# Loading and transposing the key projection weight at kernel start, and the semaphore list

A Trainium2 kernel in raw Bass, reviewed for correctness before it was run.

## The reference

~~~python
import numpy as np
import jax
import jax.numpy as jnp
def _softmax(x, axis=-1):
    return jax.nn.softmax(x, axis=axis)
def _gelu(x):
    return jax.nn.gelu(x, approximate=True)
def _silu(x):
    return jax.nn.silu(x)
def _sigmoid(x):
    return jax.nn.sigmoid(x)
def _layernorm(x, axis=-1, eps=1e-05):
    m = jnp.mean(x, axis=axis, keepdims=True)
    v = jnp.var(x, axis=axis, keepdims=True)
    return (x - m) / jnp.sqrt(v + eps)
def _scatter_add(tgt, idx, src, axis=0):
    return tgt.at[idx].add(src)
def _segment_sum(src, seg, n):
    return jax.ops.segment_sum(src, seg, n)
kernel_name = 'mk_perceiver_d1_seqx_r2_bdd742'
def setup_inputs(seed: int=0):
    np.random.seed(seed)
    _w = jnp.asarray
    def _rec_inputs():
        import jax
        import jax.numpy as jnp
        _rk = jax.random.key(seed)
        x = -0.0002928 + 1 * jax.random.normal(jax.random.fold_in(_rk, 1), (32, 32, 512), jnp.float32)
        _lenS = 32 - jax.random.randint(jax.random.fold_in(_rk, 7), (32,), 0, max(1, 32 // 4) + 1, jnp.int32)
        _lenS2 = 257 - jax.random.randint(jax.random.fold_in(_rk, 8), (32,), 0, max(1, 257 // 4) + 1, jnp.int32)
        _ctx_1024P = jax.random.normal(jax.random.fold_in(_rk, 11), (32, 16, 512), jnp.float32)
        _ctx_1024c = jax.random.dirichlet(jax.random.fold_in(_rk, 511), 0.3 * jnp.ones((16,), jnp.float32), (32, 257))
        _ctx_1024t = jnp.einsum('bsk,bkd->bsd', _ctx_1024c, _ctx_1024P)
        _ctx_1024t = _ctx_1024t * jax.lax.rsqrt(jnp.mean(jnp.square(_ctx_1024t)) + 1e-12) * 0.953939
        ctx_1024 = -1.39393e-06 + 0.999914 * (_ctx_1024t + 0.3 * jax.random.normal(jax.random.fold_in(_rk, 611), (32, 257, 512), jnp.float32))
        _validS = jnp.arange(32)[None, :] < _lenS[:, None]
        _validS2 = jnp.arange(257)[None, :] < _lenS2[:, None]
        _causal = jnp.tril(jnp.ones((32, 32), dtype=bool))
        mask_Bx1xSxS2_bf1 = jnp.ones((32, 1, 32, 257), dtype=bool)
        return (x, ctx_1024, mask_Bx1xSxS2_bf1)
    x, ctx_1024, mask_Bx1xSxS2_bf1 = _rec_inputs()
    def _L0_xattn_setup():
        import jax, jax.numpy as jnp
        import numpy as np
        D_MODEL = 512
        N_HEADS = 16
        HEAD_DIM = D_MODEL // N_HEADS
        MAX_LEN = 1024
        MAX_REL = MAX_LEN - 1
        def _relative_bias(rel_emb, tgt_len, src_len):
            rel_pos = jnp.arange(tgt_len)[:, None] - jnp.arange(src_len)[None, :]
            rel_pos = jnp.clip(rel_pos, -MAX_REL, MAX_REL) + MAX_REL
            bias = rel_emb[rel_pos]
            return jnp.transpose(bias, (2, 0, 1))[None]
        key = jax.random.key(seed)
        ks = jax.random.split(key, 12)
        B, T, S = (2, 1024, 1024)
        s = 1.0 / np.sqrt(D_MODEL)
        inp = {'query': jax.random.normal(ks[0], (B, T, D_MODEL), jnp.float32), 'key': jax.random.normal(ks[1], (B, S, D_MODEL), jnp.float32), 'value': jax.random.normal(ks[2], (B, S, D_MODEL), jnp.float32), 'attn_mask': jnp.ones((B, 1, T, S), dtype=bool), 'Wq': jax.random.normal(ks[3], (D_MODEL, D_MODEL), jnp.float32) * s, 'bq': jnp.zeros((D_MODEL,), jnp.float32), 'Wk': jax.random.normal(ks[4], (D_MODEL, D_MODEL), jnp.float32) * s, 'bk': jnp.zeros((D_MODEL,), jnp.float32), 'Wv': jax.random.normal(ks[5], (D_MODEL, D_MODEL), jnp.float32) * s, 'bv': jnp.zeros((D_MODEL,), jnp.float32), 'Wo': jax.random.normal(ks[6], (D_MODEL, D_MODEL), jnp.float32) * s, 'bo': jnp.zeros((D_MODEL,), jnp.float32), 'rel_emb': jax.random.normal(ks[7], (2 * MAX_REL + 1, N_HEADS), jnp.float32) * 0.02}
        return inp
    _L0_xattn_all = _L0_xattn_setup()
    _L0_xattn_in = {k: v for k, v in _L0_xattn_all.items() if k in ('Wq', 'bq', 'Wk', 'bk', 'Wv', 'bv', 'Wo', 'bo', 'rel_emb')}
    del _L0_xattn_all
    def _L0_attn_setup():
        import jax, jax.numpy as jnp
        import numpy as np
        import math
        T, N, D, H = (1024, 2, 512, 16)
        HD = D // H
        key = jax.random.key(seed)
        k1, k2, k3, k4, k5 = jax.random.split(key, 5)
        scale = 0.02
        return {'x': jax.random.normal(k1, (T, N, D), dtype=jnp.float32), 'q_weight': jax.random.normal(k2, (D, H, HD), dtype=jnp.float32) * scale, 'v_weight': jax.random.normal(k3, (D, H, HD), dtype=jnp.float32) * scale, 'out_w': jax.random.normal(k4, (D, D), dtype=jnp.float32) * scale, 'out_b': jax.random.normal(k5, (D,), dtype=jnp.float32) * scale}
    _L0_attn_all = _L0_attn_setup()
    _L0_attn_in = {k: v for k, v in _L0_attn_all.items() if k in ('q_weight', 'v_weight', 'out_w', 'out_b')}
    del _L0_attn_all
    def _L0_ffn_setup():
        import jax, jax.numpy as jnp
        import numpy as np
        DIM = 512
        HIDDEN = 1536
        SCALE = 1.0 / 127.0
        def _dequant(w_int, dtype):
            return w_int.astype(dtype) * jnp.asarray(SCALE, dtype)
        key = jax.random.key(seed)
        k_x, k_g, k_u, k_d = jax.random.split(key, 4)
        x = jax.random.normal(k_x, (4, 1024, DIM), dtype=jnp.float32)
        w_gate = jax.random.randint(k_g, (HIDDEN, DIM), -127, 128, dtype=jnp.int32)
        w_up = jax.random.randint(k_u, (HIDDEN, DIM), -127, 128, dtype=jnp.int32)
        w_down = jax.random.randint(k_d, (DIM, HIDDEN), -127, 128, dtype=jnp.int32)
        return {'x': x, 'w_gate': w_gate, 'w_up': w_up, 'w_down': w_down}
    _L0_ffn_all = _L0_ffn_setup()
    _L0_ffn_in = {k: v for k, v in _L0_ffn_all.items() if k in ('w_gate', 'w_up', 'w_down')}
    del _L0_ffn_all
    return {'x': x, 'ctx_1024': ctx_1024, 'mask_Bx1xSxS2_bf1': mask_Bx1xSxS2_bf1, 'L0_xattn_Wq': _L0_xattn_in['Wq'], 'L0_xattn_bq': _L0_xattn_in['bq'], 'L0_xattn_Wk': _L0_xattn_in['Wk'], 'L0_xattn_bk': _L0_xattn_in['bk'], 'L0_xattn_Wv': _L0_xattn_in['Wv'], 'L0_xattn_bv': _L0_xattn_in['bv'], 'L0_xattn_Wo': _L0_xattn_in['Wo'], 'L0_xattn_bo': _L0_xattn_in['bo'], 'L0_xattn_rel_emb': _L0_xattn_in['rel_emb'], 'L0_attn_q_weight': _L0_attn_in['q_weight'], 'L0_attn_v_weight': _L0_attn_in['v_weight'], 'L0_attn_out_w': _L0_attn_in['out_w'], 'L0_attn_out_b': _L0_attn_in['out_b'], 'L0_ffn_w_gate': _L0_ffn_in['w_gate'], 'L0_ffn_w_up': _L0_ffn_in['w_up'], 'L0_ffn_w_down': _L0_ffn_in['w_down']}
def reference(x, ctx_1024, mask_Bx1xSxS2_bf1, L0_xattn_Wq, L0_xattn_bq, L0_xattn_Wk, L0_xattn_bk, L0_xattn_Wv, L0_xattn_bv, L0_xattn_Wo, L0_xattn_bo, L0_xattn_rel_emb, L0_attn_q_weight, L0_attn_v_weight, L0_attn_out_w, L0_attn_out_b, L0_ffn_w_gate, L0_ffn_w_up, L0_ffn_w_down):
    import jax
    import jax.numpy as jnp
    def _L0_xattn_ref(query, key, value, attn_mask, Wq, bq, Wk, bk, Wv, bv, Wo, bo, rel_emb):
        import jax, jax.numpy as jnp
        import numpy as np
        D_MODEL = 512
        N_HEADS = 16
        HEAD_DIM = D_MODEL // N_HEADS
        MAX_LEN = 1024
        MAX_REL = MAX_LEN - 1
        def _relative_bias(rel_emb, tgt_len, src_len):
            rel_pos = jnp.arange(tgt_len)[:, None] - jnp.arange(src_len)[None, :]
            rel_pos = jnp.clip(rel_pos, -MAX_REL, MAX_REL) + MAX_REL
            bias = rel_emb[rel_pos]
            return jnp.transpose(bias, (2, 0, 1))[None]
        B, T, _ = query.shape
        S = key.shape[1]
        scale = HEAD_DIM ** (-0.5)
        q = (query @ Wq.T + bq).reshape(B, T, N_HEADS, HEAD_DIM).transpose(0, 2, 1, 3)
        k = (key @ Wk.T + bk).reshape(B, S, N_HEADS, HEAD_DIM).transpose(0, 2, 1, 3)
        v = (value @ Wv.T + bv).reshape(B, S, N_HEADS, HEAD_DIM).transpose(0, 2, 1, 3)
        scores = jnp.einsum('bhtd,bhsd->bhts', q, k) * scale
        scores = scores + _relative_bias(rel_emb, T, S)
        scores = jnp.where(attn_mask, scores, -jnp.inf)
        weights = jax.nn.softmax(scores, axis=-1)
        out = jnp.einsum('bhts,bhsd->bhtd', weights, v)
        out = out.transpose(0, 2, 1, 3).reshape(B, T, D_MODEL)
        return out @ Wo.T + bo
    def _L0_attn_ref(x, q_weight, v_weight, out_w, out_b):
        import jax, jax.numpy as jnp
        import numpy as np
        import math
        T, N, D, H = (1024, 2, 512, 16)
        HD = D // H
        head_dim = q_weight.shape[-1]
        inv_sqrt_d = 1.0 / math.sqrt(head_dim)
        q = jnp.einsum('tbm,mhd->tbhd', x, q_weight)
        q_sq = jnp.einsum('tbhd,tbhd->tbh', q, q)
        squared_dist = q_sq[:, None] + q_sq[None, :] - 2.0 * jnp.einsum('tbhd,sbhd->tsbh', q, q)
        attn_logits = -squared_dist * inv_sqrt_d
        attn_weights = jax.nn.softmax(attn_logits, axis=1)
        A = jnp.einsum('mhd,nhd->hmn', q_weight, q_weight) * inv_sqrt_d
        XA = jnp.einsum('tbm,hmn->tbhn', x, A)
        PXA = jnp.einsum('tsbh,sbhm->tbhm', attn_weights, XA)
        PXAV = jnp.einsum('tbhm,mhd->tbhd', PXA, v_weight).reshape(x.shape[0], x.shape[1], -1)
        return PXAV @ out_w.T + out_b
    def _L0_ffn_ref(x, w_gate, w_up, w_down):
        import jax, jax.numpy as jnp
        import numpy as np
        DIM = 512
        HIDDEN = 1536
        SCALE = 1.0 / 127.0
        def _dequant(w_int, dtype):
            return w_int.astype(dtype) * jnp.asarray(SCALE, dtype)
        wg = _dequant(w_gate, x.dtype)
        wu = _dequant(w_up, x.dtype)
        wd = _dequant(w_down, x.dtype)
        gate = jnp.einsum('bsd,hd->bsh', x, wg)
        up = jnp.einsum('bsd,hd->bsh', x, wu)
        h = jax.nn.silu(gate) * up
        return jnp.einsum('bsh,dh->bsd', h, wd)
    x = x + _L0_xattn_ref(_layernorm(x, axis=-1), ctx_1024, ctx_1024, mask_Bx1xSxS2_bf1, L0_xattn_Wq, L0_xattn_bq, L0_xattn_Wk, L0_xattn_bk, L0_xattn_Wv, L0_xattn_bv, L0_xattn_Wo, L0_xattn_bo, L0_xattn_rel_emb)
    x = x + _L0_attn_ref(_layernorm(x, axis=-1), L0_attn_q_weight, L0_attn_v_weight, L0_attn_out_w, L0_attn_out_b)
    x = x + _L0_ffn_ref(_layernorm(x, axis=-1), L0_ffn_w_gate, L0_ffn_w_up, L0_ffn_w_down)
    return x
_drawn_inputs = setup_inputs
def setup_inputs(seed=0):
    import zlib
    import numpy as np
    out = dict(_drawn_inputs(seed))
    spreads = {'L0_xattn_bq': (0.0, 0.299),
     'L0_xattn_bk': (0.0, 2.0),
     'L0_xattn_bv': (0.0, 0.1),
     'L0_xattn_bo': (0.0, 0.1)}
    factors = {'L0_xattn_rel_emb': 25.85,
     'L0_attn_q_weight': 8.0,
     'L0_attn_v_weight': 8.0,
     'L0_attn_out_w': 8.0,
     'L0_attn_out_b': 8.0}
    for name, (base, spread) in spreads.items():
        noise = np.random.default_rng([zlib.crc32(name.encode()), seed]).standard_normal(out[name].shape)
        drawn = base * np.exp(spread * noise) if base else spread * noise
        out[name] = jnp.asarray(drawn.astype(out[name].dtype))
    for name, factor in factors.items():
        out[name] = (out[name] * factor).astype(out[name].dtype)
    return out
~~~

## The kernel before

This version passed the check below.

Parts that the change does not touch are left out, as marked.

~~~python
import math
from contextlib import ExitStack
import concourse.bass as bass
from concourse import mybir
ALU = mybir.AluOpType
ACT = mybir.ActivationFunctionType
AX = mybir.AxisListType
F32 = mybir.dt.float32
F32R = mybir.dt.float32r
I32 = mybir.dt.int32
U8 = mybir.dt.uint8
P = 128
BANK = 512
Q32 = 32
HI, LO = 0, 1
PASSES = ((HI, HI), (HI, LO), (LO, HI))
def perceiver_kernel(
    nc, x, ctx_in, mask, wq, bq, wk, bk, wv, bv, wo, bo, rel_emb, q_weight, v_weight, out_w, out_b,
    w_gate, w_up, w_down, out,
):
    NB, T, D = x.shape
    S = ctx_in.shape[1]
    HD = q_weight.shape[2]
    H = q_weight.shape[1]
    HID = w_gate.shape[0]
    DC = D // P
    G = H * HD // P
    HG = P // HD
    TOK = NB * T
    NT = TOK // P
    SF = 2 * P
    SP_ = S + 1
    NPAIR = NB // 2
    NJ = HID // P
    MAX_REL = (rel_emb.shape[0] - 1) // 2
    RL = T + S - 1
    SCALE = float(HD) ** -0.5
    INV = 1.0 / math.sqrt(HD)
    WSCALE = 1.0 / 127.0
    EPS = 1e-5
    WK = HID * D // (NB // 2) // P
    W_EXACT = 256
    assert (T, HD, D, S, NB) == (Q32, Q32, BANK, SF + 1, Q32) and RL <= 288
    RLP = 288
    rel_dram = nc.dram_tensor("rel_scratch", (H, RLP), F32, kind="Internal").ap()
    with ExitStack() as keep:
        def sb(name, shape, dt=F32, stack=keep):
            return stack.enter_context(nc.sbuf_tensor(name, shape, dt))
        def sem(name):
            return keep.enter_context(nc.semaphore(name))
        bank = [keep.enter_context(nc.psum_tensor(f"bank{i}", [P, BANK], F32)) for i in range(8)]
# ... lines 52 to 77 left out
        V = sb("V", [P, 2, 4, D], F32, ph1)
# ... lines 79 to 84 left out
        PT = sb("PT", [P, 2, 2, BANK], F32, ph1)
# ... lines 86 to 97 left out
        rsum = sb("rsum", [P, 2, G], F32, ph1)
        wk_nat = Pn[:].rearrange("p a g s -> p (a g s)")[:, 0:DC * D].rearrange("p (c n) -> p c n", c=DC)
        wv_nat = PT[:].rearrange("p a c s -> p (a c s)")[:, 0:DC * D].rearrange("p (c n) -> p c n", c=DC)
        wq_nat = biasmask[:].rearrange("p a g s -> p (a g s)")[:, 0:DC * D].rearrange("p (c n) -> p c n", c=DC)
        maskf_rel = maskf[:].rearrange("p b s -> p (b s)")[0:H, 0:RLP]
        vt_sb = ctxn[:, 1, 1]
        tkeys_sb = ctxn[:, 1, 2]
        tail_nat = ctxn[:, 1, 0]
        ctailT = ctxT[:, :, :, 0:P]
        ph1.close()
        ph0 = ExitStack()
        sb("over_wkT_to_V", [P, 7 * DC * D], F32, ph0)
        wqT_hi = sb("wqT_hi", [P, DC, D], F32R, ph0)
        xnT = sb("xnT", [P, DC, TOK], F32R, ph0)
        sb("over_relbias_to_kT", [P, 3 * G * S + 2 * DC * BANK + 4 * G * SP_], F32, ph0)
        xnT_lo0 = sb("xnT_lo0", [P, DC, D], F32R, ph0)
        sb("over_Pn", [P, 2 * G * SP_ - DC * D], F32, ph0)
        wqT_lo = sb("wqT_lo", [P, DC, D], F32R, ph0)
        ph0.close()
        wqT = (wqT_hi, wqT_lo)
        xnT_lo = (xnT_lo0, ctxT[:, 1])
        ph2 = ExitStack()
        MBD_TO_ZT = G * P + 2 * G * 4 * P + 2 * D + NT * H + 2 * H + 2 * H * Q32 + 5 * H * Q32 + 3 * H \
            + H * 4 * Q32 + G * P + 816
        vw = sb("vw", [P, DC, D], F32, ph2)
        ow_nat = sb("ow_nat", [P, DC, D], F32, ph2)
        owT = sb("owT", [P, DC, D], F32, ph2)
        w2 = sb("w2", [P, G, D], F32, ph2)
        wo_nat = sb("wo_nat", [P, DC, D], F32, ph2)
        qw = sb("qw", [P, DC, D], F32, ph2)
        woT = sb("woT", [P, DC, D], F32, ph2)
        xh_first = sb("xh_first", [P, 4, D], F32, ph2)
        sb("over_oT", [P, G, TOK], F32, ph2)
        q2T = sb("q2T", [P, G, TOK], F32, ph2)
        q2n = sb("q2n", [P, NT, D], F32, ph2)
        mbd = sb("mbd", [P, G, P], F32, ph2)
        q2bd = sb("q2bd", [P, 2, G, 4, HG, Q32], F32, ph2)
        sq = sb("sq", [P, 2, D], F32, ph2)
        qsq = sb("qsq", [P, NT, H], F32, ph2)
        hqsq = sb("hqsq", [P, 2, H], F32, ph2)
        dq = sb("dq", [P, 2, H, Q32], F32, ph2)
        lg = sb("lg", [P, H, Q32], F32, ph2)
        lg2 = sb("lg2", [P, H, Q32], F32, ph2)
        e2 = sb("e2", [P, H, Q32], F32, ph2)
        p2 = sb("p2", [P, H, Q32], F32, ph2)
        p2T = sb("p2T", [P, H, Q32], F32, ph2)
        m2 = sb("m2", [P, H], F32, ph2)
        s2 = sb("s2", [P, H], F32, ph2)
        rs2 = sb("rs2", [P, H], F32, ph2)
        pbd = sb("pbd", [P, H, 4, Q32], F32, ph2)
        zT = sb("zT", [P, G, P], F32, ph2)
        sb("under_w_saved", [P, 816], F32, ph2)
        w_int = sb("w_int", [P, 2, 3, D], I32, ph2)
        w_f = sb("w_f", [P, 2, 3, D], F32, ph2)
        ph2.close()
        oT2 = oT[:].rearrange("p g t b -> p g (t b)")
        xh = (xh_first, wo_nat)
        ph2q = ExitStack()
        qwp = sb("qwp", [P, 2, DC, D], F32R, ph2q)
        sb("over_owT_to_q2T", [P, 10 * DC * D], F32, ph2q)
        xn2_hi = sb("xn2_hi", [P, 2, DC, BANK], F32R, ph2q)
        sb("over_mbd_to_zT", [P, MBD_TO_ZT], F32, ph2q)
        xn2_lo = sb("xn2_lo", [P, DC, TOK], F32R, ph2q)
        ph2q.close()
        ph3 = ExitStack()
        wT = sb("wT", [P, 2, 3, 2, D], F32R, ph3)
        sb("over_w2", [P, G, D], F32, ph3)
        xn3T = sb("xn3T", [P, 2, DC, TOK], F32R, ph3)
        xh3 = sb("xh3", [P, NT, D], F32, ph3)
        sg = sb("sg", [P, BANK], F32, ph3)
        hf = sb("hf", [P, BANK], F32, ph3)
        hT = sb("hT", [P, 2, 2, BANK], F32R, ph3)
        w_saved = sb("w_saved", [P, NJ, 3, D], F32, ph3)
        ph3.close()
        bc_in = sem("bc_in")
        scan_in, scanned, wtop_made, wtop_filled, wide_made = (
            sem(n) for n in ("scan_in", "scanned", "wtop_made", "wtop_filled", "wide_made"))
        wk_in, wv_in, wq_in, x_in, tail_in, xr_in, bias_in = (
            sem(n) for n in ("wk_in", "wv_in", "wq_in", "x_in", "tail_in", "xr_in", "bias_in"))
        rel_in, rel_out, relb_in = (sem(n) for n in ("rel_in", "rel_out", "relb_in"))
        ctx_in_s = [sem(f"ctx_in{i}") for i in range(2)]
        mask_in = sem("mask_in")
        const_made = sem("const_made")
        passed = sem("passed")
        pool_step = sem("pool_step")
        split_filled, hi_made, lo_made = sem("split_filled"), sem("hi_made"), sem("lo_made")
        wv_filled, wv_hi, wv_lo = sem("wv_filled"), sem("wv_hi"), sem("wv_lo")
        wq_filled, wq_hi, wq_lo = sem("wq_filled"), sem("wq_hi"), sem("wq_lo")
        xt_filled, xt_hi, xt_lo = sem("xt_filled"), sem("xt_hi"), sem("xt_lo")
        q_filled, q_made = sem("q_filled"), sem("q_made")
        vt_filled, vt_made = sem("vt_filled"), sem("vt_made")
        ptdiag_made, tail_filled, otail_made, tail_added = (
            sem(n) for n in ("ptdiag_made", "tail_filled", "otail_made", "tail_added"))
        bq_made = sem("bq_made")
        v_filled, v_made = sem("v_filled"), sem("v_made")
        s_filled, s_biased = sem("s_filled"), sem("s_biased")
        max_made, exp_done, rs_made, norm_done = (
            sem(n) for n in ("max_made", "exp_done", "rs_made", "norm_done"))
        pt_filled, pt_made = sem("pt_filled"), sem("pt_made")
        o_filled, o_moved = sem("o_filled"), sem("o_moved")
        qbd_made, bm_made, ktail_made = sem("qbd_made"), sem("bm_made"), sem("ktail_made")
        ln_step, ln_var, ln_std, xh_made, xh_used = (
            sem(n) for n in ("ln_step", "ln_var", "ln_std", "xh_made", "xh_used"))
        ob_made = sem("ob_made")
        w_b_in = sem("w_b_in")
        w_in2 = sem("w_in2")
        ow_in = sem("ow_in")
        wt_filled, wt_made = sem("wt_filled"), sem("wt_made")
        m_filled, m_made = sem("m_filled"), sem("m_made")
        r1_filled, x1_made = sem("r1_filled"), sem("x1_made")
        xb_made = sem("xb_made")
        x2t_filled, x2t_hi, x2t_lo = sem("x2t_filled"), sem("x2t_hi"), sem("x2t_lo")
        qw_hi, qw_lo = sem("qw_hi"), sem("qw_lo")
        q2_filled, q2_made = sem("q2_filled"), sem("q2_made")
        qn_filled, qn_made = sem("qn_filled"), sem("qn_made")
        dq_made, l_filled, l_read, e2_made, p2T_made, pbd_made = (
            sem(n) for n in ("dq_made", "l_filled", "l_read", "e2_made", "p2T_made", "pbd_made"))
        l2_made = sem("l2_made")
        q2bd_made = sem("q2bd_made")
        sq_read = sem("sq_read")
        z_filled, z_moved = sem("z_filled"), sem("z_moved")
        dve2 = sem("dve2")
        y_filled, x2_made = sem("y_filled"), sem("x2_made")
        x3_filled, x3_hi, x3_lo = sem("x3_filled"), sem("x3_hi"), sem("x3_lo")
        wi_in = [sem(f"wi_in{i}") for i in range(2)]
        wf_made, w_kept = sem("wf_made"), sem("w_kept")
        fw_filled, fw_hi, fw_lo = sem("fw_filled"), sem("fw_hi"), sem("fw_lo")
        g_filled, g_made = sem("g_filled"), sem("g_made")
        u_filled, h_made, h_hi, h_lo = sem("u_filled"), sem("h_made"), sem("h_hi"), sem("h_lo")
        d_done, acc_filled, x3_made = sem("d_done"), sem("acc_filled"), sem("x3_made")
        out_stored = sem("out_stored")
        zero_made = sem("zero_made")
        N0 = DC + 2
        F_CTX0, F_TAIL = DC, 3 * DC
        QN_BANK = (4, 7, 4, 7, 6, 7, 6, 7)
        WV_AFTER = ((0, 1), (2, 3), (), ())
        X2_BANK = (0, 1, 4, 7)
        X3_BANK = ((5, 6, 7, 3), (4, 5, 6, 7))
        O_BANK = (7, 2)
        KEYS_AFTER = (1, 3, 6, 7)
        ORDER = ((0, 0), (1, 0), (0, 1), (1, 1), (0, 2), (0, 3), (1, 2), (1, 3))
        block = keep.enter_context(nc.Block())
        def at(q):
            return F_CTX0 if isinstance(q, int) and q == 0 else N0 + 8 * q
        def wait_alone(eng, s, value):
            eng.wait_ge(s, value)
            eng.sem_inc(passed, 1)
        x_bt = x.rearrange("b t m -> (b t) m").rearrange("(i p) m -> p i m", p=P)
        @block.sync
        def _(sp):
            def w_nat(w):
                return w.rearrange("(c p) n -> p c n", p=P)
            def load_bias(src):
                sp.dma_start(ob_bc[:], src.rearrange("(o n) -> o n", o=1).to_broadcast([P, D])).then_inc(bc_in, 16)
            def load_ctx(q, par):
                for b in range(2):
                    sp.dma_start(ctxn[:, par, 2 * b:2 * b + 2, :],
                                 ctx_in[2 * q + b, 0:SF, :].rearrange("(c p) m -> p c m", p=P)
                                 ).then_inc(ctx_in_s[par], 16)
            def load_mask(q):
                for b in range(2):
                    for h in range(HG):
                        sp.dma_start(masku[h * T:(h + 1) * T, b, :], mask[2 * q + b, 0, :, :]
                                     ).then_inc(mask_in, 16)
            sp.dma_start(wk_nat, w_nat(wk)).then_inc(wk_in, 16)
            load_ctx(0, 0)
            sp.dma_start(wv_nat, w_nat(wv)).then_inc(wv_in, 16)
            sp.dma_start(xres[:], x_bt).then_inc(x_in, 16)
            sp.dma_start(wq_nat, w_nat(wq)).then_inc(wq_in, 16)
            sp.wait_ge(zero_made, 1)
            sp.dma_start(tail_nat[0:NB, :], ctx_in[:, SF, :]).then_inc(tail_in, 16)
            load_mask(0)
            load_bias(bo)
            sp.wait_ge(rel_out, 16)
            for t in range(T):
                src = bass.AP(rel_dram.tensor, T - 1 - t, [[RLP, HG], [HG * RLP, G], [1, S]])
                sp.dma_start(relbias[t:P:T, :, :], src).then_inc(relb_in, 16)
            sp.wait_ge(xt_filled, 8)
            x_t = x.rearrange("b (i t) m -> t b i m", t=4)
            for t in range(4):
                sp.dma_start(xres[t * NB:(t + 1) * NB, :, :], x_t[t]).then_inc(xr_in, 16)
            sp.wait_ge(split_filled, F_TAIL + 2)
            sp.wait_ge(vt_filled, 3)
            load_ctx(1, 1)
            def next_ctx(q, par):
                wait_alone(sp, split_filled, N0 + 8 * q + 4)
                load_ctx(q + 2, par)
            def load_scan(q):
                for k, w in enumerate((w_gate, w_up, w_down)):
                    flat = w.rearrange("a b -> (a b)").rearrange("(s p k) -> p s k", p=P, k=WK)
                    sp.dma_start(w_scan[:, k:k + 1, :], flat[:, bass.ds(q, 1), :]).then_inc(scan_in, 16)
            def step(p, par, ctx_more):
                wait_alone(sp, bm_made, 2 * p + 2)
                load_mask(p + 1)
                if ctx_more:
                    next_ctx(p + 2, par)
                wait_alone(sp, scanned, p + 1)
                load_scan(p + 1)
            load_scan(0)
            next_ctx(0, 0)
            next_ctx(1, 1)
            with sp.Fori(0, (NPAIR - 4) // 2) as it:
                for u in range(2):
                    step(2 * it + u, u, True)
            for p in range(NPAIR - 4, NPAIR - 1):
                if p == NPAIR - 2:
                    sp.wait_ge(split_filled, N0 + 8 * (NPAIR - 1) + 4)
                    sp.dma_start(wo_nat[:], w_nat(wo)).then_inc(w_b_in, 16)
                    sp.dma_start(qw[:], q_weight.rearrange("(c p) h d -> p c (h d)", p=P)).then_inc(w_in2, 16)
                step(p, p % 2, False)
            last = NPAIR - 1
            sp.wait_ge(split_filled, N0 + 8 * last + 8)
            sp.dma_start(vw[:], v_weight.rearrange("(c p) h d -> p c (h d)", p=P)).then_inc(w_in2, 16)
            sp.dma_start(ow_nat[:], w_nat(out_w)).then_inc(ow_in, 16)
            sp.wait_ge(xb_made, NT)
            load_bias(out_b)
            sp.wait_ge(q2_made, 8)
            def load_w(j, par):
                sp.dma_start(w_int[:, par, 0, :], w_gate[bass.ds(j * P, P), :]).then_inc(wi_in[par], 16)
                sp.dma_start(w_int[:, par, 1, :], w_up[bass.ds(j * P, P), :]).then_inc(wi_in[par], 16)
                sp.dma_start(w_int[:, par, 2, :].rearrange("p (c k) -> p c k", c=DC),
                             w_down[:, bass.ds(j * P, P)].rearrange("(c p) k -> p c k", p=P)
                             ).then_inc(wi_in[par], 16)
            for j in range(2):
                load_w(j, j)
            with sp.Fori(0, (NJ - 2) // 2) as it:
                for u in range(2):
                    wait_alone(sp, wf_made, 6 * it + 3 * (u + 1))
                    load_w(2 * it + (u + 2), u)
            out_t = out.rearrange("b (i t) m -> t b i m", t=4)
            for i in range(0, NT, 2):
                sp.wait_ge(x3_made, i + 2)
                for t in range(4):
                    sp.dma_start(out_t[t][:, i:i + 2, :], xres[t * NB:(t + 1) * NB, i:i + 2, :]
                                 ).then_inc(out_stored, 16)
            sp.wait_ge(out_stored, 16 * 4 * NT // 2)
        @block.gpsimd
        def _(pool):
            step_n = [0]
            def link(ins):
                step_n[0] += 1
                ins.then_inc(pool_step, 1)
                pool.wait_ge(pool_step, step_n[0])
            pool.memset(tail_nat, 0.0).then_inc(zero_made, 1)
            link(pool.memset(ident[:], 0.0))
            link(pool.memset(blockmask[:], 1.0))
            link(pool.memset(eye32[:], 0.0))
            pool.affine_select(out=ident[:], in_=ident[:], compare_op=ALU.not_equal, fill=1.0, base=0,
                               pattern=[[-1, P]], channel_multiplier=1).then_inc(const_made, 1)
            bm3 = blockmask[:].rearrange("p (h d) -> p h d", h=HG)
            link(pool.affine_select(out=bm3, in_=bm3, compare_op=ALU.is_ge, fill=0.0, base=0,
                                    pattern=[[-Q32, HG], [0, Q32]], channel_multiplier=1))
            link(pool.affine_select(out=bm3, in_=bm3, compare_op=ALU.is_ge, fill=0.0, base=Q32 - 1,
                                    pattern=[[Q32, HG], [0, Q32]], channel_multiplier=-1))
            for k in range(HG):
                link(pool.affine_select(out=eye32[:], in_=eye32[:], compare_op=ALU.not_equal, fill=1.0,
                                        base=-Q32 * k, pattern=[[-1, Q32]], channel_multiplier=1))
            pool.tensor_scalar(halfneg[:], blockmask[:], -0.5, None, ALU.mult).then_inc(const_made, 1)
            with nc.allow_non_contiguous_dma(reason="small bias rows, once"):
                for name_ap, w in ((bqc, bq), (bkc, bk), (bvc, bv)):
# ... lines 358 to 425 left out
            for i in range(NT):
# ... lines 427 to 434 left out
                if i == 1:
                    pool.wait_ge(xh_made, 2 * NT)
                    pool.wait_ge(bc_in, 32)
                for j in (0, 1) if i == 1 else (i,) if i >= 2 else ():
# ... lines 439 to 451 left out
        def _(pe):
            def mm3(dst, lhs, rhs, first, last, passes=PASSES):
                for n, (a, b) in enumerate(passes):
                    ins = pe.matmul(dst, lhs(a), rhs(b), start=first and n == 0, stop=last and n == len(passes) - 1)
                return ins
            def turn(q, par, m):
                pe.wait_ge(lo_made, at(q) + m - 1)
                for i in range(4):
                    ins = pe.transpose(bank[m % 2][:, i * P:(i + 1) * P],
                                       ctxn[:, par, i, m * P:(m + 1) * P], ident[:])
                ins.then_inc(split_filled, 1)
            def keys(q, g):
                pe.wait_ge(lo_made, at(q) + 4 + max(g - 1, 0))
                for m in range(DC):
                    ins = mm3(bank[g % 2][:], lambda a: wkT[:, a, m, g * P:(g + 1) * P],
                              lambda b: ctxT[:, b, m, :], m == 0, m == DC - 1)
                ins.then_inc(split_filled, 1)
            def values(q, i, first):
                if not (first and i < 2):
                    pe.wait_ge(v_made, 4 * q + i - 1)
                for m in range(DC):
                    ins = mm3(bank[2 + i % 2][:], lambda a: ctxT[:, a, m, i * P:(i + 1) * P],
                              lambda b: wvT[:, b, m, :], m == 0, m == DC - 1)
                ins.then_inc(v_filled, 1)
            def scores(p, n, first):
                b, g = ORDER[n]
                if n == 0:
                    pe.wait_ge(lo_made, N0 + 8 * p + 8)
                    pe.wait_ge(qbd_made, p + 1)
                    if not first:
                        pe.wait_ge(otail_made, p)
                if not (first and n < 2):
                    pe.wait_ge(s_biased, 8 * p + n - 1)
                ins = mm3(bank[4 + n % 2][:, 0:SP_], lambda a: qbd[:, a, b, g, :],
                          lambda c: kT[:, c, g, b, :], True, True)
                ins.then_inc(s_filled, 1)
            def probs_turn(p, b, c):
                n = 2 * b + c
                if c == 0:
                    pe.wait_ge(norm_done, 2 * p + b + 1)
                if n >= 2:
                    pe.wait_ge(pt_made, 4 * p + n - 1)
                for g in range(G):
                    ins = pe.transpose(bank[(6, 5)[n % 2]][:, g * P:(g + 1) * P], Pn[:, b, g, c * P:(c + 1) * P],
                                       ident[:])
                ins.then_inc(pt_filled, 1)
            def attend(p, par, b, first=False, more=True):
                pe.wait_ge(pt_made, 4 * p + 2 * b + 2)
                if b == 0:
                    pe.wait_ge(v_made, 4 * p + 4)
                else:
                    pe.wait_ge(v_made, 4 * p + (8 if more else 4))
                if b == 0 and not first:
                    pe.wait_ge(o_moved, 2 * p)
                for g in range(G):
                    cols = slice(g * P, (g + 1) * P)
                    for c in range(2):
                        ins = pe.matmul(bank[O_BANK[b]][:, cols], V[:, par, 2 * b + c, cols], PT[:, b, c, cols],
                                        start=c == 0, stop=c == 1)
                ins.then_inc(o_filled, 1)
            def tail(p):
                pe.wait_ge(ptdiag_made, p + 1)
                pe.matmul(bank[4][:, 0:2 * G * T], blockmask[:], ptdiag[:].rearrange("p b g t -> p (b g t)"),
                          start=True, stop=True).then_inc(tail_filled, 1)
            def ctx_wait(q, par):
                pe.wait_ge(ctx_in_s[par], 16 * q + 32 - 16 * par)
            def step(p, par, first=False, more=True):
                q = p + 1
                for n in range(8):
                    scores(p, n, first)
                    if n in KEYS_AFTER:
                        keys(q, KEYS_AFTER.index(n))
                if not first:
                    pe.wait_ge(o_moved, 2 * p)
                for i in range(4):
                    values(q, i, False)
                    probs_turn(p, i // 2, i % 2)
                if more:
                    ctx_wait(p + 2, par)
                    turn(p + 2, par, 0)
                tail(p)
                if more:
                    turn(p + 2, par, 1)
                attend(p, par, 0, first)
                if more:
                    turn(p + 2, par, 2)
                    turn(p + 2, par, 3)
                attend(p, par, 1)
            pe.wait_ge(const_made, 2)
            def turn_rows(fill, nat, cols_of):
                if fill >= 2:
                    pe.wait_ge(lo_made, fill - 1)
                for c in range(DC):
                    ins = pe.transpose(bank[fill % 2][:, c * P:(c + 1) * P], cols_of(nat, c), ident[:])
                ins.then_inc(split_filled, 1)
            pe.wait_ge(wk_in, 16)
            for k in range(DC):
                turn_rows(k, wk_nat, lambda nat, c: nat[:, c, k * P:(k + 1) * P])
            ctx_wait(0, 0)
            for m in range(DC):
                turn(0, 0, m)
            def turn_weight0(nat, k, b, filled, split):
                if k >= 2:
                    pe.wait_ge(split, k - 1)
                for c in range(DC):
                    ins = pe.transpose(bank[b + k % 2][:, c * P:(c + 1) * P], nat[:, c, k * P:(k + 1) * P], ident[:])
                ins.then_inc(filled, 1)
            for g in range(G):
                keys(0, g)
                if g == 0:
                    pe.wait_ge(wv_in, 16)
                for k in WV_AFTER[g]:
                    turn_weight0(wv_nat, k, 4, wv_filled, wv_lo)
            pe.wait_ge(wv_lo, DC)
            for i in range(4):
                values(0, i, True)
            pe.wait_ge(tail_in, 16)
            turn_rows(F_TAIL, tail_nat, lambda nat, c: nat[:, c * P:(c + 1) * P])
            def turn_x(n):
                half, k = divmod(n, DC)
                pe.wait_ge(xh_made, 4 * half + 4)
                if n >= 2:
                    pe.wait_ge(xt_lo, n - 1)
                for c in range(4):
                    ins = pe.transpose(bank[6 + n % 2][:, c * P:(c + 1) * P],
                                       xres[:, 4 * half + c, k * P:(k + 1) * P], ident[:])
                ins.then_inc(xt_filled, 1)
            for n in range(DC):
                turn_x(n)
            pe.wait_ge(wq_in, 16)
            pe.wait_ge(v_made, 4)
            for w, b in ((wvT, 4), (wkT, 5)):
                for k in (0, 1) if b == 4 else (2, 3):
                    turn_weight0(wq_nat, k, 2, wq_filled, wq_lo)
                if b == 4:
                    pe.wait_ge(lo_made, F_TAIL + 1)
                for k in range(DC):
                    ins = mm3(bank[b][:], lambda a: ctailT[:, a, k, :], lambda c: w[:, c, k, :], k == 0, k == DC - 1)
                ins.then_inc(vt_filled, 1)
            def queries(n):
                half, g = divmod(n, G)
                pe.wait_ge(xt_lo, 4 * half + 4)
                if n >= 2:
                    pe.wait_ge(q_made, n - 1)
                cols = slice(half * BANK, (half + 1) * BANK)
                for k in range(DC):
                    ins = mm3(bank[2 + n % 2][:], lambda a: wqT[a][:, k, g * P:(g + 1) * P],
                              lambda b: xnT_lo[half][:, k, :] if b else xnT[:, k, cols], k == 0, k == DC - 1)
                ins.then_inc(q_filled, 1)
            pe.wait_ge(wq_lo, DC)
            queries(0)
            pe.wait_ge(vt_made, 2)
            turn_rows(F_TAIL + 1, tkeys_sb, lambda nat, c: nat[:, c * P:(c + 1) * P])
            for g in range(G):
                ins = pe.transpose(bank[4][:, g * P:(g + 1) * P], vt_sb[:, g * P:(g + 1) * P], ident[:])
            ins.then_inc(vt_filled, 1)
            for n in (1, 2):
                queries(n)
                turn_x(2 * n + 2)
                turn_x(2 * n + 3)
            for n in range(3, 8):
                queries(n)
            ctx_wait(1, 1)
            for m in range(DC):
                turn(1, 1, m)
            pe.wait_ge(q_made, 8)
            step(0, 0, first=True)
            with pe.Fori(0, (NPAIR - 4) // 2) as it:
                for u in range(2):
                    step(2 * it + 1 + u, (1 + u) % 2)
            step(NPAIR - 3, 1)
            step(NPAIR - 2, 0, more=False)
            last = NPAIR - 1
            def turn_weight(n):
                nat, k = (wo_nat, ow_nat)[n // DC], n % DC
                if k == 0:
                    pe.wait_ge((w_b_in, ow_in)[n // DC], 16)
                if n >= 2:
                    pe.wait_ge(wt_made, n - 1)
                for c in range(DC):
                    ins = pe.transpose(bank[n % 2][:, c * P:(c + 1) * P], nat[:, c, k * P:(k + 1) * P], ident[:])
                ins.then_inc(wt_filled, 1)
            for g in range(G):
                scores(last, 2 * g, False)
                scores(last, 2 * g + 1, False)
                turn_weight(g)
            pe.wait_ge(w_in2, 32)
            for g in range(G):
                cols = slice(g * P, (g + 1) * P)
                for k in range(DC):
                    ins = pe.matmul(bank[3][:, cols], vw[:, k, cols], qw[:, k, cols], start=k == 0, stop=k == DC - 1)
            ins.then_inc(m_filled, 1)
            for n in range(4):
# ... lines 645 to 656 left out
            def turn_x2(half):
                pe.wait_ge(xh_made, 8 + 4 * half + 4)
                if half:
                    pe.wait_ge(x2t_lo, DC)
# ... lines 661 to 676 left out
            def queries2(half, groups):
                cols = slice(half * BANK, (half + 1) * BANK)
                pe.wait_ge(x2t_lo, 4 * half + 4)
                pe.wait_ge(qw_lo, DC)
                for g in groups:
# ... lines 682 to 684 left out
                    for k in range(DC):
                        ins = mm3(bank[5 + n % 2][:], lambda a: qwp[:, a, k, g * P:(g + 1) * P],
                                  lambda b: xn2_lo[:, k, cols] if b else xn2_hi[:, half, k, :], k == 0, k == DC - 1)
                    ins.then_inc(q2_filled, 1)
            def turn_q2(i):
# ... lines 690 to 696 left out
            def logits2(i):
# ... lines 698 to 701 left out
                L = bank[i % 2]
# ... lines 703 to 749 left out
            def turn_x3(half):
                pe.wait_ge(xh_made, 16 + 4 * half + 4)
                if half == 0:
                    pe.wait_ge(qn_made, NT)
# ... lines 754 to 833 left out
        def _(act):
# ... lines 835 to 857 left out
            for i in range(4):
                values_out(0, 0, i)
                if i == 1:
                    act.wait_ge(ln_var, 1)
                    act.activation(std[:], ve[:], ACT.Sqrt).then_inc(ln_std, 1)
            act.wait_ge(split_filled, F_TAIL + 1)
            act.copy(ctailT[:, HI], bank[F_TAIL % 2][:].rearrange("p (k r) -> p k r", k=DC)).then_inc(hi_made, 1)
# ... lines 865 to 904 left out
            def out_move(p, b):
                act.wait_ge(o_filled, 2 * p + b + 1)
                for h in range(HG):
                    rows = slice(h * Q32, (h + 1) * Q32)
                    src = bank[O_BANK[b]][rows, :].rearrange("p (g h t) -> p g h t", g=G, h=HG)[:, :, h, :]
                    ins = act.copy(oT[rows, :, :, bass.ds(2 * p + b, 1)], src.unsqueeze(3))
# ... lines 911 to 951 left out
            def sqrt_(half, n):
                act.wait_ge(ln_var, n)
                act.activation(std[:, 4 * half:4 * half + 4], ve[:, 4 * half:4 * half + 4], ACT.Sqrt
                               ).then_inc(ln_std, 1)
            def x2t_out(half):
                for k in range(DC):
# ... lines 958 to 978 left out
            def pbd_out(i):
# ... lines 980 to 982 left out
                for n in range(4):
                    rows = slice(n * Q32, (n + 1) * Q32)
                    ins = act.copy(pbd[rows, :, n, :], p2T[rows, :, :])
                ins.then_inc(pbd_made, 1)
# ... lines 987 to 1066 left out
        def _(dve):
            ln_n = [0]
            def link(ins):
                ln_n[0] += 1
                ins.then_inc(ln_step, 1)
                dve.wait_ge(ln_step, ln_n[0])
            def newton(r):
                link(dve.reciprocal(r0[:, r], std[:, r]))
# ... lines 1075 to 1078 left out
            def layernorm(tiles, dst, slot, stds):
# ... lines 1080 to 1085 left out
                link(ins)
                r = slice(lo, lo + n)
                dve.tensor_scalar(ve[:, r], mv[:, r, 1], EPS, None, ALU.add).then_inc(ln_var, 1)
                dve.wait_ge(ln_std, stds)
                newton(r)
                for i in tiles:
                    dve.tensor_scalar(dst[:, i - slot, :], xres[:, i, :], mv[:, i, 0:1], rstd[:, i:i + 1],
                                      ALU.subtract, ALU.mult).then_inc(xh_made, 1)
            def turn_lo(q, m):
                dve.wait_ge(hi_made, at(q) + m + 1)
# ... lines 1096 to 1218 left out
            def ln_start(half):
# ... lines 1220 to 1222 left out
                link(ins)
                dve.tensor_scalar(ve[:, lo:lo + 4], mv[:, lo:lo + 4, 1], EPS, None, ALU.add).then_inc(ln_var, 1)
            def ln_rstd(half, stds):
                dve.wait_ge(ln_std, stds)
                newton(slice(4 * half, 4 * half + 4))
            def ln_end(half, dst):
                lo = 4 * half
                for i in range(lo, lo + 4):
                    dve.tensor_scalar(dst[:, i - lo, :], xres[:, i, :], mv[:, i, 0:1], rstd[:, i:i + 1],
                                      ALU.subtract, ALU.mult).then_inc(xh_made, 1)
            def ln_tiles(half, dst, stds):
                ln_start(half)
                ln_rstd(half, stds)
                ln_end(half, dst)
            def x2_low(half):
                for k in range(DC):
                    dve.wait_ge(x2t_hi, DC * half + k + 1)
                    cols = slice(half * BANK, (half + 1) * BANK)
                    dve.tensor_tensor(xn2_lo[:, k, cols], bank[X2_BANK[k]][:], xn2_hi[:, half, k, :].bitcast(F32),
                                      ALU.subtract).then_inc(x2t_lo, 1)
            for i in range(NT):
# ... lines 1244 to 1312 left out
            def x3_low(half):
                cols = slice(half * BANK, (half + 1) * BANK)
                for k in range(DC):
                    b = bank[X3_BANK[half][k]]
                    dve.wait_ge(x3_hi, 4 * half + k + 1)
                    dve.tensor_tensor(xn3T[:, LO, k, cols], b[:], xn3T[:, HI, k, cols].bitcast(F32),
                                      ALU.subtract).then_inc(x3_lo, 1)
            def w_lo(n, par, w, saved=False):
# ... lines 1321 to 1369 left out
_INS = ["x", "ctx_1024", "mask_Bx1xSxS2_bf1", "L0_xattn_Wq", "L0_xattn_bq", "L0_xattn_Wk", "L0_xattn_bk",
        "L0_xattn_Wv", "L0_xattn_bv", "L0_xattn_Wo", "L0_xattn_bo", "L0_xattn_rel_emb", "L0_attn_q_weight",
        "L0_attn_v_weight", "L0_attn_out_w", "L0_attn_out_b", "L0_ffn_w_gate", "L0_ffn_w_up", "L0_ffn_w_down"]
_OUTS = [((32, 32, 512), "float32")]
def kernel(**inputs):
# ... lines 1375 to 1379 left out
    for name in _INS:
# ... lines 1381 to 1384 left out
        args.append(nc.dram_tensor(f"in_{name}", a.shape, mybir.dt.from_np(a.dtype), kind="ExternalInput").ap())
    for i, (shape, dtype) in enumerate(_OUTS):
        args.append(nc.dram_tensor(f"out_{i}", shape, mybir.dt.from_np(_np.dtype(dtype)), kind="ExternalOutput").ap())
# ... lines 1388 to 1391 left out
~~~

## The change

The key weight is the first thing the kernel needs, and one 1 MiB load kept TensorE idle until every byte had arrived. The load is now cut into four column chunks of 128, each a DMA of its own on the sync queue. TensorE waits for chunk `k` only before it transposes the blocks of that chunk, so the first transposes overlap the rest of the load. A semaphore named `xh_used` is dropped from the list.

~~~diff
--- before.py
+++ after.py
@@ -195,10 +195,9 @@
             sem(n) for n in ("max_made", "exp_done", "rs_made", "norm_done"))
         pt_filled, pt_made = sem("pt_filled"), sem("pt_made")
         o_filled, o_moved = sem("o_filled"), sem("o_moved")
         qbd_made, bm_made, ktail_made = sem("qbd_made"), sem("bm_made"), sem("ktail_made")
-        ln_step, ln_var, ln_std, xh_made, xh_used = (
-            sem(n) for n in ("ln_step", "ln_var", "ln_std", "xh_made", "xh_used"))
+        ln_step, ln_var, ln_std, xh_made = (sem(n) for n in ("ln_step", "ln_var", "ln_std", "xh_made"))
         ob_made = sem("ob_made")
         w_b_in = sem("w_b_in")
         w_in2 = sem("w_in2")
         ow_in = sem("ow_in")
@@ -258,9 +257,11 @@
                 for b in range(2):
                     for h in range(HG):
                         sp.dma_start(masku[h * T:(h + 1) * T, b, :], mask[2 * q + b, 0, :, :]
                                      ).then_inc(mask_in, 16)
-            sp.dma_start(wk_nat, w_nat(wk)).then_inc(wk_in, 16)
+            for k in range(DC):
+                cols = slice(k * P, (k + 1) * P)
+                sp.dma_start(wk_nat[:, :, cols], w_nat(wk)[:, :, cols]).then_inc(wk_in, 16)
             load_ctx(0, 0)
             sp.dma_start(wv_nat, w_nat(wv)).then_inc(wv_in, 16)
             sp.dma_start(xres[:], x_bt).then_inc(x_in, 16)
             sp.dma_start(wq_nat, w_nat(wq)).then_inc(wq_in, 16)
@@ -543,10 +544,10 @@
                     pe.wait_ge(lo_made, fill - 1)
                 for c in range(DC):
                     ins = pe.transpose(bank[fill % 2][:, c * P:(c + 1) * P], cols_of(nat, c), ident[:])
                 ins.then_inc(split_filled, 1)
-            pe.wait_ge(wk_in, 16)
             for k in range(DC):
+                pe.wait_ge(wk_in, 16 * (k + 1))
                 turn_rows(k, wk_nat, lambda nat, c: nat[:, c, k * P:(k + 1) * P])
             ctx_wait(0, 0)
             for m in range(DC):
                 turn(0, 0, m)
~~~

## The check

The check is the build for the chip, then a run in the instruction-level simulator with its race detector on. The run must end, and the outputs must be finite and agree with the reference within bounds. The ways it can end:

A. it passes
B. a data race: two accesses to the same memory (SBUF, PSUM or DRAM) that nothing orders, a PSUM bank conflict among them
C. a semaphore race: a wait that different increments can meet, or an increment or clear that is not ordered with a wait and can change what the wait sees
D. deadlock or hang: instructions wait on each other for ever, whether the build finds the cycle, the simulator stops, or the run times out
E. NaN or inf turns up in an output or on the way
F. wrong values: finite, but they differ from the reference by more than the check allows
G. a read of memory that was never written or still holds another tile's data, or an access out of bounds
H. the build refuses the kernel: no space, an operand or instruction that the hardware rules do not allow, or a check of the builder such as low-precision accumulation
I. the chip stops the program with an error

## The review, before the run

**Shapes and addresses.** `wk_nat` is `[P, DC, D]` over the start of `Pn`. `wk_nat[:, :, cols]` and `w_nat(wk)[:, :, cols]` are both `[128, 4, 128]` fp32, with contiguous 512-byte runs. The four column ranges are disjoint and together cover 0 to 511. `turn_rows(k, ...)` reads `nat[:, c, k * P:(k + 1) * P]` for every `c`, which is exactly chunk `k`. No byte stays unwritten, and the DMAs do not overlap one another. Safe.

**PSUM banks in the transposes.** `turn_rows` fills `bank[fill % 2]` and still waits `lo_made >= fill - 1` from fill 2 on. `split_filled` still rises once per fill, so later values such as `at(q)` and `F_TAIL` keep their meaning. Safe.

**Reuse of `wk_nat`.** It aliases `Pn`, which is written later by the softmax. The last wait, for `k = 3`, is `16 * 4 = 64`, the sum of all four increments. All four loads have landed before anything downstream of it. Safe.

**Removed semaphore.** `xh_used` appears in the shown code only where it is created. A use in an omitted line would be a NameError at build, but a deliberate removal makes that unlikely.

**`wk_in`, the place that deserves the least trust.** Four DMAs are issued back to back:

`sp.dma_start(wk_nat[:, :, cols], w_nat(wk)[:, :, cols]).then_inc(wk_in, 16)`

The sync engine waits for nothing between them, so all four can be in flight together. All raise the same semaphore. TensorE then runs `pe.wait_ge(wk_in, 16 * (k + 1))` with thresholds 16, 32, 48 and 64.

Only 64 names a definite set of increments. The threshold 16 is meant to mean that chunk 0 has landed, but increments of chunk 1, 2 or 3 count toward it equally well. The threshold 32 can be met by any two of the four, and 48 by any three.

The waits are sound only if DMAs from one queue complete in issue order. The Trainium skill's page "DMA: Bandwidth & Descriptors" says they do not. A transfer is spread over up to 16 engines that finish independently, each posting +1, and completion is not FIFO per issuing engine. Both sides here have 128 as their outermost dimension, so each chunk uses 16 engines. A count of 16 may be 10 engines of chunk 0 plus 6 of chunk 1, with six engines' share of chunk 0 still missing. That page describes this shared-semaphore case and asks for one semaphore per transfer in flight.

No other line closes the gap. For `k = 0` and `k = 1`, `turn_rows` has no `lo_made` wait. For `k = 2` and `k = 3` that wait only orders bank reuse, not the arrival of data. `const_made` concerns the masks and the identity.

**Contrast with the rest of the kernel.** The shown loads avoid the pattern. `wk_in`, `wv_in`, `wq_in`, `x_in` and `tail_in` were one semaphore per load. `ctx_in_s[par]` takes two DMAs, and `ctx_wait` asks for 32, 64 and so on, always the full sum. The next load of that parity is issued only after `split_filled` shows that the previous one was consumed. `w_in2` is waited for by TensorE at its total, 32. The old `wk_in` wait of 16 was the total of one DMA.

**How it would show.** A detector that asks which increments can satisfy a wait should object to `wk_in` at 16. The same gap could be reported as a data race between the DMA write and the PE transpose on `wk_nat`. If the simulator treats one queue as FIFO, the values are correct and the run passes. There is no deadlock, because the total of 64 always arrives. Numerics are unchanged.

A sound form keeps the four chunks and gives each its own semaphore, `wk_in[k]`, waited at 16.

Chances: A 15%, B 9%, C 71%, D 1%, E 0.5%, F 0.5%, G 1%, H 2%, I 0%.

Forecast: C.

## The result

The version failed with a semaphore race.

~~~text
SemaphoreRace: PE (I-734) waits for semaphore $106 wk_in >= 16, which can be met by SP (I-52) (incremented it to 16) and also by SP (I-55) (incremented it to 64): on hardware the wait may pass after either.
~~~

## The repair

A later version passed the same check. Against the failing version:

~~~diff
--- before.py
+++ after.py
@@ -166,20 +166,21 @@
         xh3 = sb("xh3", [P, NT, D], F32, ph3)
         sg = sb("sg", [P, BANK], F32, ph3)
         hf = sb("hf", [P, BANK], F32, ph3)
         hT = sb("hT", [P, 2, 2, BANK], F32R, ph3)
         w_saved = sb("w_saved", [P, NJ, 3, D], F32, ph3)
         ph3.close()
         bc_in = sem("bc_in")
         scan_in, scanned, wtop_made, wtop_filled, wide_made = (
             sem(n) for n in ("scan_in", "scanned", "wtop_made", "wtop_filled", "wide_made"))
-        wk_in, wv_in, wq_in, x_in, tail_in, xr_in, bias_in = (
-            sem(n) for n in ("wk_in", "wv_in", "wq_in", "x_in", "tail_in", "xr_in", "bias_in"))
+        wk_in = [sem(f"wk_in{i}") for i in range(2)]
+        wv_in, wq_in, x_in, tail_in, xr_in, bias_in = (
+            sem(n) for n in ("wv_in", "wq_in", "x_in", "tail_in", "xr_in", "bias_in"))
         rel_in, rel_out, relb_in = (sem(n) for n in ("rel_in", "rel_out", "relb_in"))
         ctx_in_s = [sem(f"ctx_in{i}") for i in range(2)]
         mask_in = sem("mask_in")
         const_made = sem("const_made")
         passed = sem("passed")
         pool_step = sem("pool_step")
         split_filled, hi_made, lo_made = sem("split_filled"), sem("hi_made"), sem("lo_made")
         wv_filled, wv_hi, wv_lo = sem("wv_filled"), sem("wv_hi"), sem("wv_lo")
         wq_filled, wq_hi, wq_lo = sem("wq_filled"), sem("wq_hi"), sem("wq_lo")
@@ -252,21 +253,21 @@
                 for b in range(2):
                     sp.dma_start(ctxn[:, par, 2 * b:2 * b + 2, :],
                                  ctx_in[2 * q + b, 0:SF, :].rearrange("(c p) m -> p c m", p=P)
                                  ).then_inc(ctx_in_s[par], 16)
             def load_mask(q):
                 for b in range(2):
                     for h in range(HG):
                         sp.dma_start(masku[h * T:(h + 1) * T, b, :], mask[2 * q + b, 0, :, :]
                                      ).then_inc(mask_in, 16)
-            for k in range(DC):
-                cols = slice(k * P, (k + 1) * P)
-                sp.dma_start(wk_nat[:, :, cols], w_nat(wk)[:, :, cols]).then_inc(wk_in, 16)
+            for part in range(2):
+                cols = slice(part * D // 2, (part + 1) * D // 2)
+                sp.dma_start(wk_nat[:, :, cols], w_nat(wk)[:, :, cols]).then_inc(wk_in[part], 16)
             load_ctx(0, 0)
             sp.dma_start(wv_nat, w_nat(wv)).then_inc(wv_in, 16)
             sp.dma_start(xres[:], x_bt).then_inc(x_in, 16)
             sp.dma_start(wq_nat, w_nat(wq)).then_inc(wq_in, 16)
             sp.wait_ge(zero_made, 1)
             sp.dma_start(tail_nat[0:NB, :], ctx_in[:, SF, :]).then_inc(tail_in, 16)
             load_mask(0)
             load_bias(bo)
             sp.wait_ge(rel_out, 16)
@@ -540,19 +541,20 @@
                 attend(p, par, 1)
             pe.wait_ge(const_made, 2)
             def turn_rows(fill, nat, cols_of):
                 if fill >= 2:
                     pe.wait_ge(lo_made, fill - 1)
                 for c in range(DC):
                     ins = pe.transpose(bank[fill % 2][:, c * P:(c + 1) * P], cols_of(nat, c), ident[:])
                 ins.then_inc(split_filled, 1)
             for k in range(DC):
-                pe.wait_ge(wk_in, 16 * (k + 1))
+                if k % 2 == 0:
+                    pe.wait_ge(wk_in[k // 2], 16)
                 turn_rows(k, wk_nat, lambda nat, c: nat[:, c, k * P:(k + 1) * P])
             ctx_wait(0, 0)
             for m in range(DC):
                 turn(0, 0, m)
             def turn_weight0(nat, k, b, filled, split):
                 if k >= 2:
                     pe.wait_ge(split, k - 1)
                 for c in range(DC):
                     ins = pe.transpose(bank[b + k % 2][:, c * P:(c + 1) * P], nat[:, c, k * P:(k + 1) * P], ident[:])
~~~

## Why

The fault is one semaphore shared by four loads and waited on at partial sums. The sync engine issues, for `k` from 0 to 3,

`sp.dma_start(wk_nat[:, :, cols], w_nat(wk)[:, :, cols]).then_inc(wk_in, 16)`

No wait stands between the four, so all can be in flight together. TensorE runs `pe.wait_ge(wk_in, 16 * (k + 1))` before each `turn_rows(k, ...)`, at 16, 32, 48 and 64.

A counter cannot say who raised it. The wait at 16 is meant to say that columns 0 to 127 have landed, but any one of the four loads, or a mixture of their partial completions, brings the count to 16. In the same way 32 is met by any two loads and 48 by any three. Only 64 needs all four.

The message fits this arithmetic. The threshold 16 occurs only in the trip `k = 0`, since `16 * (0 + 1)` is 16. Each load adds 16, and the ids I-52 and I-55 are three apart, so they fit the first and the fourth of the four loads in issue order, with counts of 16 and 64. The tool says that the wait on `wk_in >= 16` may pass after I-52, the first, or after I-55, the fourth. If the count of 16 is a mixture of partial completions, TensorE can transpose blocks from columns 0 to 127 while the first chunk is still being written.

Nothing else orders chunk 0 before its transposes. `turn_rows` waits on `lo_made` only from `fill >= 2`, and that wait guards bank reuse. `const_made` covers the masks and the identity.

In the repair, two things together remove the fault. `wk_in = [sem(f"wk_in{i}") for i in range(2)]` gives each load a semaphore of its own, and the load raises `wk_in[part]`. The wait becomes `pe.wait_ge(wk_in[k // 2], 16)`, and 16 is now the full total of that semaphore, so only one load can meet it. Part 0 covers columns 0 to 255, which trips `k = 0` and `k = 1` read. Part 1 covers 256 to 511, for `k = 2` and `k = 3`. The odd trips need no wait, because TensorE has already passed the wait for the same part.

This cures the fault rather than silencing the check: each transpose now follows the arrival of the half of the weight that holds the bytes it reads. The load is still split, so the first transposes can still start before the whole weight has landed.

Going from four chunks to two is not what removes the race. Four chunks with four semaphores, each waited on at 16, should be as sound (not run). Two chunks sharing one semaphore and waited on at 16 and 32 would keep the fault (not run). Dropping `xh_used` has nothing to do with it: the repair does not bring the name back, and that version passed.

The evidence does not settle why the tool names I-55 and not the two loads between, whether the waits at 32 and 48 would have been reported next, or whether the simulated values were right. Why the repair chose two parts is not shown either.

## On a chip

By the skill page "DMA: Bandwidth & Descriptors" it can do harm: loads in flight on one semaphore can fill each other's count, and stale partitions were seen on trn2 in one test program. Here TensorE could transpose parts of `wk_nat` before they arrive and build a wrong `wkT`; the page mentions no error for such a read. No chip run of this kernel is shown.

## The review in hindsight

The review named the fault, its place and the letter. The deciding step was to ask what each threshold proves: "Only 64 names a definite set of increments." It then looked for another ordering and closed that way out by noting that `turn_rows` has no `lo_made` wait for the first two fills.

The comparison with the other shown loads helped as well. It showed that the previous version waited on `wk_in` at its total, so the change turned a total into partial sums.

Its proposed form, one semaphore per chunk waited on at 16, is the principle of the repair, which uses two chunks instead of four. Its judgement that removing `xh_used` was probably harmless is confirmed, since the repaired version passes without it. No real flaw in the argument shows.

## What to carry to other kernels

When one load is split into several that are in flight together, so that a consumer can start early, check that each wait threshold is the full total of every increment that can have been issued on its semaphore by then. A partial sum such as `16 * (k + 1)` over loads in flight together does not say which DMA landed, even when all were issued from one queue in order. Give each load that is in flight and waited for separately its own semaphore, or wait for the sum of all.
